# A change to a kernel

A Trainium2 kernel in raw Bass. Each change is traced through the code before it is run; then its result is given, and at the end why.

## The inputs

From the reference program:

~~~python
kernel_name = 'mk_gnn_ffn_d1_gnn_r32_d41fe6'
~~~

The reference program's inputs, by name, type and shape:

~~~text
x: float32 [96, 1024]
src: int32 [1536]
dst: int32 [1536]
edge_type_5: int32 [1536]
L0_gnn_edge_type_weights: float32 [4]
L0_gnn_wq: float32 [1024, 1024]
L0_gnn_bq: float32 [1024]
L0_gnn_wk: float32 [1024, 1024]
L0_gnn_bk: float32 [1024]
L0_gnn_wv: float32 [1024, 1024]
L0_gnn_bv: float32 [1024]
L0_gnn_wiq: float32 [1024, 1024]
L0_gnn_biq: float32 [1024]
L0_gnn_wik: float32 [1024, 1024]
L0_gnn_bik: float32 [1024]
L0_gnn_wiv: float32 [1024, 1024]
L0_gnn_biv: float32 [1024]
L0_gnn_wo: float32 [1024, 1024]
L0_gnn_bo: float32 [1024]
L0_ffn_W1: float32 [8, 1024, 128]
L0_ffn_b1: float32 [8, 128]
L0_ffn_W2: float32 [8, 128, 1024]
L0_ffn_b2: float32 [8, 1024]
L0_ffn_Wr: float32 [1024, 8]
L0_ffn_br: float32 [8]
~~~

## The kernel

This version passes the check below. Lines that stand in the diff are not repeated here, as marked.

~~~python
from contextlib import ExitStack
import concourse.bass as bass
from concourse import mybir
# ... lines 4 to 9 stand in the diff
P = 128
N = 96
D = 1024
KT = D // P
HEADS = 16
HD = D // HEADS
EDGES = 1536
EC = EDGES // P
EXPERTS = 8
TYPES = 4
EPS = 1e-5
SCALE = 1.0 / HD ** 0.5
# ... lines 22 to 35 stand in the diff
            return ctx.enter_context(nc.sbuf_tensor(name, shape, dt))
        def bank(name):
# ... lines 38 to 91 stand in the diff
        tw = sb("tw", [N, 4, TYPES])
        smax = sb("smax", [N, 4, 4])
        ssum = sb("ssum", [N, 4, 4])
        sinv = sb("sinv", [N, 4, 4])
        logit = sb("logit", [N, EXPERTS])
        top = sb("top", [N, 8])
        ntop = sb("ntop", [N, 1])
# ... lines 99 to 118 stand in the diff
        squared = sem("squared")
# ... lines 120 to 126 stand in the diff
        rows_ready = sem("rows_ready")
        keys_done = sem("keys_done")
        keys_out = sem("keys_out")
        codes_ready = sem("codes_ready")
# ... lines 131 to 175 stand in the diff
            pool.memset(mean_w[:, :], 1.0 / D).then_inc(const_done, 1)
            pool.memset(ones[:, :], 1.0).then_inc(const_done, 1)
            pool.memset(mhalf[:, :], -0.5).then_inc(const_done, 1)
            pool.memset(ident[:, :], 0.0).then_inc(pool_step, 1)
            pool.memset(later[:, :], 1.0).then_inc(pool_step, 1)
            pool.wait_ge(pool_step, 2)
            pool.affine_select(out=ident[:, :], in_=ident[:, :], compare_op=ALU.not_equal, fill=1.0, base=0,
                               pattern=[[-1, P]], channel_multiplier=1).then_inc(const_done, 1)
            pool.affine_select(out=later[:, :], in_=later[:, :], compare_op=ALU.is_gt, fill=0.0, base=0,
                               pattern=[[1, P]], channel_multiplier=-1).then_inc(const_done, 1)
            pool.iota(iota_i[:, :], pattern=[[1, N]], base=0, channel_multiplier=0).then_inc(pool_step, 1)
            pool.iota(key_w_i[:, :], pattern=[[0, P]], base=N, channel_multiplier=1 - N).then_inc(pool_step, 1)
            pool.wait_ge(pool_step, 4)
# ... lines 189 to 204 stand in the diff
            act.dma_start(ecol[:, :, :], edge_cols).then_inc(edges_landed, 16)
# ... lines 206 to 236 stand in the diff
            def then(ins):
# ... lines 238 to 245 stand in the diff
                return bias[:, m, PER * p:PER * (p + 1)].unsqueeze(2).to_broadcast([P, PER, N])
            rstd_pair = rstd[:, :].unsqueeze(1).to_broadcast([P, PER, N])
# ... lines 248 to 273 stand in the diff
            dve.tensor_tensor(code[:, :], code[:, :], ecol_f[:, 2, :], ALU.add).then_inc(codes_ready, 1)
# ... lines 275 to 313 stand in the diff
                                      ALU.is_equal, ALU.add, accum_out=dup[:, 0, c:c + 1])
                then(dve.scalar_tensor_tensor(same[:, P * c:P * (c + 1)], keys[:, P * c:P * (c + 1)],
                                              key_col[:, c:c + 1], later[:, :], ALU.is_equal, ALU.mult,
                                              accum_out=dup[:, 1, c:c + 1]))
            def one_hot_sources():
                then(dve.tensor_tensor(dup[:, 0], dup[:, 0], dup[:, 1], ALU.add))
                then(dve.scalar_tensor_tensor(dup[:, 1], dup[:, 0], float(P), ecol_f[:, 0, :], ALU.mult, ALU.add))
                dve.tensor_tensor(src_hot[:, :, :], iota_f[:, :].unsqueeze(1).to_broadcast([P, EC, N]),
                                  dup[:, 1, :].unsqueeze(2).to_broadcast([P, EC, N]), ALU.is_equal)\
                    .then_inc(src_ready, 1)
            def build_mask():
                dve.wait_ge(tw_ready, 1)
                then(dve.scalar_tensor_tensor(tw[:, 1, :], tw[:, 0, :], 0.0, tw[:, 3, :], ALU.max, ALU.add))
                dve.wait_ge(cells_done, 1)
                then(dve.scalar_tensor_tensor(cell_t[:, :], aux[3][0:N, 0:N], 0.0, ident[0:N, 0:N],
                                              ALU.is_equal, ALU.mult))
                then(dve.scalar_tensor_tensor(cell[:, :], cell_t[:, :], float(TYPES), aux[3][0:N, 0:N],
                                              ALU.mult, ALU.add))
                then(dve.tensor_scalar(mask[:, :], cell[:, :], 0.0, ABSENT, ALU.is_equal, ALU.mult))
                for t in range(TYPES):
                    then(dve.tensor_scalar(cell_t[:, :], cell[:, :], float(t + 1), tw[:, 1, t:t + 1],
                                           ALU.is_equal, ALU.mult))
# ... lines 336 to 342 stand in the diff
                dve.wait_ge(scores_out, g + 1)
                then(dve.tensor_reduce(smax[:, g], s, axis=AX_X, op=ALU.max))
                dve.tensor_tensor(s, s, smax[:, g].unsqueeze(2).to_broadcast([N, 4, N]), ALU.subtract)\
# ... lines 346 to 367 stand in the diff
            scores(1)
            evacuate(17)
            normalise(0)
            scores(2)
            evacuate(18)
            normalise(1)
            scores(3)
# ... lines 375 to 466 stand in the diff
            pe.wait_ge(const_done, 7)
            pe.wait_ge(part_ready, 1)
            nc.tensor.matmul(stat[:, 0:N], mean_w[:, :], part[:, 0], start=True, stop=True).then_inc(mean_done, 1)
            for i in range(WARM_2):
                nc.tensor.matmul(acc[ACC - 1][:, :], warm[:, 0:P], warm[:, :], start=True, stop=True)
# ... lines 472 to 485 stand in the diff
            for c in range(EC):
                last = nc.tensor.matmul(aux[3][0:N, 0:N], src_hot[:, c], dst_hot[:, c],
# ... lines 488 to 494 stand in the diff
                last = nc.tensor.matmul(aux[g][0:N, N * i:N * (i + 1)], q2[s:s + HD, h // 2], k2[s:s + HD, h // 2],
                                        start=True, stop=True)
# ... lines 497 to 562 stand in the diff
    import numpy as np
# ... lines 564 to 596 stand in the diff
~~~

## The check

Each version is built for the chip and then run in the instruction-level simulator with its race detector on. The run must end, and the outputs must be finite and agree with the reference within bounds. A version can fail by a data race, a semaphore race, a deadlock, NaN or inf, wrong values, a read of memory that it has not written, or a refusal by the build. The simulator fills memory that was never written with NaN and refuses most reads of bytes that still belong to an earlier tile.

## Change 1, to the kernel above

~~~diff
--- before.py
+++ after.py
@@ -4,6 +4,7 @@
 ALU = mybir.AluOpType
 ACT = mybir.ActivationFunctionType
 F32 = mybir.dt.float32
+F32R = mybir.dt.float32r
 BF16 = mybir.dt.bfloat16
 I32 = mybir.dt.int32
 AX_X = mybir.AxisListType.X
@@ -22,14 +23,20 @@
 ABSENT = -1.0e30
 WQ, WK, WIQ, WIK, WV, WIV, WO, W1, W2 = range(9)
 MATS = 9
+STATIONARY = 5
 PER = 2
-CPM = KT // PER
+HALF = D // 2
+KG = KT // 2
+CPM = 4
 CHUNKS = MATS * CPM
-RING = 16
+NAT = STATIONARY * CPM
+FIRST_SPLIT = NAT + CPM
+RING = 10
+PARTS = 4
 WARM = 11
 WARM_2 = 4
 ACC = 3
-def gnn_ffn_kernel(nc, xT, weights, cols, edge_cols, edge_rows, type_weights, br, b2, out):
+def gnn_ffn_kernel(nc, xT, x, weights, cols, edge_cols, edge_rows, type_weights, bo, b1, br, b2, out):
     ctx = ExitStack()
     with ctx:
         def sb(name, shape, dt=F32):
@@ -38,54 +45,64 @@
             return ctx.enter_context(nc.psum_tensor(name, [P, 512], F32))
         def sem(name):
             return ctx.enter_context(nc.semaphore(name))
-        ring = sb("ring", [P, RING, PER, KT, P])
-        x_sb = sb("x_sb", [P, KT, N])
+        ring = sb("ring", [P, RING, KG, HALF])
+        w_hi = sb("w_hi", [P, PARTS, KG, HALF], F32R)
+        w_lo = sb("w_lo", [P, PARTS, KG, HALF], F32R)
         xc = sb("xc", [P, KT, N])
-        sq = sb("sq", [P, KT, N])
         q = sb("q", [P, KT, N])
         k = sb("k", [P, KT, N])
         q2 = sb("q2", [P, KT, N])
         k2 = sb("k2", [P, KT, N])
-        v, v2 = q, k
-        v2n = sb("v2n", [N, KT, P])
-        prob = sb("prob", [N, 4, 4, N])
-        probT = sb("probT", [N, 4, 4, N])
-        ao = sb("ao", [P, KT, N])
-        x1 = sb("x1", [P, KT, N])
-        early = sb("early", [P, 2, KT, N])
-        hid = early[:, 0]
-        res = early[:, 1]
-        gate_diag = sb("gate_diag", [N, EXPERTS, N])
-        part = sb("part", [P, 4, N])
+        x_sb, sq = q2, k2
+        v = q
+        ao = k
+        xnT = q
+        a_hi = sb("a_hi", [P, KT, N], F32R)
+        a_lo = sb("a_lo", [P, KT, N], F32R)
+        g_hi = sb("g_hi", [P, KT, N], F32R)
+        g_lo = sb("g_lo", [P, KT, N], F32R)
+        v2n = sb("v2n", [N, HEADS, HD])
+        prob = sb("prob", [P, 4, 4, N])
+        probT = sb("probT", [P, 4, 4, N])
+        x1_all = sb("x1_all", [P, D])
+        x1 = x1_all[0:N, :]
+        hid_all = sb("hid_all", [P, D])
+        hid = hid_all[0:N, :]
+        res = v2n[:, :, :].rearrange("p h d -> p (h d)")
+        b1_all = sb("b1_all", [P, D])
+        b1_sb = b1_all[0:N, :]
+        stats = sb("stats", [N, 2, 6])
+        moments = sb("moments", [N, 2])
+        part = sb("part", [P, 2, N])
         rstd = sb("rstd", [P, N])
-        rscr = sb("rscr", [P, N])
-        rstd_n = sb("rstd_n", [N, 1])
-        rscr_n = sb("rscr_n", [N, 1])
-        cols_sb = sb("cols_sb", [P, 8 + EXPERTS, 8])
-        bias = cols_sb[:, 0:8, :]
-        wr = cols_sb[:, 8:16, :]
-        b2_sb = sb("b2_sb", [EXPERTS, D])
+        rscr_n = sb("rscr_n", [N, 2])
+        rstd_n = sb("rstd_n", [N, 2])
+        rdiag = sb("rdiag", [N, N])
+        cols_sb = sb("cols_sb", [P, 6 + EXPERTS, 8])
+        bias = cols_sb[:, 0:6, :]
+        wr = cols_sb[:, 6:14, :]
+        b2_sb = prob[0:EXPERTS, :, :, :].rearrange("p g h n -> p (g h n)")[:, 0:D]
         br_sb = sb("br_sb", [N, EXPERTS])
         ident = sb("ident", [P, P])
         mean_w = sb("mean_w", [P, P])
-        ones = sb("ones", [P, P])
-        mhalf = sb("mhalf", [P, N])
+        ones = sb("ones", [N, P])
+        mhalf = sb("mhalf", [N, 1])
         ecol = sb("ecol", [P, 3, EC], I32)
         ecol_f = sb("ecol_f", [P, 3, EC])
-        erow = prob[0:2, :, :, :].rearrange("p g h n -> p (g h n)").bitcast(I32)
-        erow_b = v2n[0:2, :, :].rearrange("p t d -> p (t d)").bitcast(BF16)[:, 0:EDGES]
+        erow = probT[0:2, :, :, :].rearrange("p g h n -> p (g h n)").bitcast(I32)
+        erow_b = v2n[0:2, :, :].rearrange("p h d -> p (h d)").bitcast(BF16)[:, 0:EDGES]
         key_w = sb("key_w", [2, P], BF16)
         key_w_i = sb("key_w_i", [2, P], I32)
-        keys = early[:, :, :, :].rearrange("p a t n -> p (a t n)")
+        keys = prob[:, :, :, :].rearrange("p g h n -> p (g h n)")
         key_col = sb("key_col", [P, EC])
-        later = sb("later", [P, P])
-        same = x1[:, :, :].rearrange("p t n -> p (t n)").bitcast(BF16)
+        later = x1_all[:, 0:P]
+        same = k2[:, :, :].rearrange("p t n -> p (t n)").bitcast(BF16)
         dup = sb("dup", [P, 2, EC])
         code = sb("code", [P, EC])
-        iota_i = sb("iota_i", [P, N], I32)
-        iota_f = sb("iota_f", [P, N])
-        src_hot = sb("src_hot", [P, EC, N], BF16)
-        dst_hot = sb("dst_hot", [P, EC, N], BF16)
+        iota_i = x1_all[:, P:P + N].bitcast(I32)
+        iota_f = x1_all[:, P + N:P + 2 * N]
+        src_hot = k2[:, :, :].rearrange("p t n -> p (t n)").bitcast(BF16)[:, 0:EC * N].rearrange("p (c n) -> p c n", c=EC)
+        dst_hot = hid_all[:, :].bitcast(BF16)[:, 0:EC * N].rearrange("p (c n) -> p c n", c=EC)
         cell = sb("cell", [N, N])
         cell_t = sb("cell_t", [N, N])
         mask = sb("mask", [N, N])
@@ -99,20 +116,24 @@
         gate = sb("gate", [N, EXPERTS])
         gsum = sb("gsum", [N, 2])
         gateT = sb("gateT", [EXPERTS, N])
-        warm = sb("warm", [P, 512], BF16)
+        warm = b1_all[:, 0:256].bitcast(BF16)
         acc = [bank(f"acc{i}") for i in range(ACC)]
         aux = [bank(f"aux{i}") for i in range(4)]
         stat = bank("stat")
         w_landed = [sem(f"w_landed{i}") for i in range(RING)]
         x_landed = sem("x_landed")
+        xn_landed = sem("xn_landed")
         cols_landed = sem("cols_landed")
         edges_landed = sem("edges_landed")
         rows_landed = sem("rows_landed")
         small_landed = sem("small_landed")
+        b2_landed = sem("b2_landed")
         const_done = sem("const_done")
         warm_ready = sem("warm_ready")
         chunk_done = sem("chunk_done")
         evac = sem("evac")
+        hi_done = sem("hi_done")
+        lo_done = sem("lo_done")
         part_ready = sem("part_ready")
         mean_done = sem("mean_done")
         centered = sem("centered")
@@ -120,7 +141,10 @@
         sq_ready = sem("sq_ready")
         var_done = sem("var_done")
         var_out = sem("var_out")
-        rstd_ready = sem("rstd_ready")
+        rstd_n_ready = sem("rstd_n_ready")
+        rdiag_ready = sem("rdiag_ready")
+        rstd_done = sem("rstd_done")
+        xb_ready = sem("xb_ready")
         step = sem("step")
         pool_step = sem("pool_step")
         act_step = sem("act_step")
@@ -131,45 +155,67 @@
         src_ready = sem("src_ready")
         dst_ready = sem("dst_ready")
         cells_done = sem("cells_done")
-        cells_out = sem("cells_out")
         tw_ready = sem("tw_ready")
         scores_done = sem("scores_done")
         scores_out = sem("scores_out")
+        prob_ready = sem("prob_ready")
         exped = sem("exped")
-        prob_ready = sem("prob_ready")
         prob_normed = sem("prob_normed")
         probT_done = sem("probT_done")
         probT_out = sem("probT_out")
-        v2n_done = sem("v2n_done")
         v2n_out = sem("v2n_out")
         heads_done = sem("heads_done")
-        ao_out = sem("ao_out")
+        ao_ready = sem("ao_ready")
+        ao_hi = sem("ao_hi")
+        ao_lo = sem("ao_lo")
+        x1_ready = sem("x1_ready")
+        normed = sem("normed")
+        xnT_done = sem("xnT_done")
+        xn_hi = sem("xn_hi")
+        xnT_out = sem("xnT_out")
+        xn_lo = sem("xn_lo")
         logits_done = sem("logits_done")
         logits_ready = sem("logits_ready")
         gate_exped = sem("gate_exped")
         gate_ready = sem("gate_ready")
         gateT_done = sem("gateT_done")
         gateT_out = sem("gateT_out")
-        diag_ready = sem("diag_ready")
-        gate_rows_done = sem("gate_rows_done")
-        scaled = sem("scaled")
+        hid_ready = sem("hid_ready")
         gelu_done = sem("gelu_done")
-        hid_ready = sem("hid_ready")
+        weighed = sem("weighed")
+        hidT_done = sem("hidT_done")
+        hid_hi = sem("hid_hi")
+        hid_lo = sem("hid_lo")
+        res_ready = sem("res_ready")
         stored = sem("stored")
         block = ctx.enter_context(nc.Block())
         def half(t, p):
             return t[:, PER * p:PER * (p + 1), :]
+        def quad(t, i):
+            return t[:, KG * i:KG * (i + 1), :]
+        def cut(t, i):
+            return t[:, HALF * i:HALF * (i + 1)]
+        def quad_psum(b):
+            return b[:, 0:KG * N].rearrange("p (t n) -> p t n", t=KG)
+        nat_bank = {(m, h): [acc[0], acc[1], acc[2], stat][2 * (m % 2 == 0) + h] for m in (WIV, WO, W1, W2) for h in (0, 1)}
+        def chunk_of(c):
+            return c // CPM, c % CPM // 2, c % 2
         @block.sync
         def _(sp):
             sp.dma_start(x_sb[:, :, :], xT).then_inc(x_landed, 16)
             for c in range(CHUNKS):
                 if c >= RING:
-                    sp.wait_ge(chunk_done, c - RING + 1)
+                    old = c - RING
+                    if old < FIRST_SPLIT:
+                        sp.wait_ge(chunk_done, old + 1)
+                    else:
+                        sp.wait_ge(lo_done, old - FIRST_SPLIT + 1)
                 sp.dma_start(ring[:, c % RING], weights[c]).then_inc(w_landed[c % RING], 16)
-            for p in range(CPM):
-                sp.wait_ge(evac, CPM * W2 + p + 1)
-                sp.dma_start(out[:, PER * p:PER * (p + 1), :], half(res, p)).then_inc(stored, 16)
-            sp.wait_ge(stored, 16 * CPM)
+            for i in range(3):
+                sp.wait_ge(res_ready, i + 1)
+                lo, hi = (0, HALF, 3 * HALF // 2, D)[i:i + 2]
+                sp.dma_start(out[:, lo:hi], res[:, lo:hi]).then_inc(stored, 16)
+            sp.wait_ge(stored, 16 * 3)
         @block.gpsimd
         def _(pool):
             pool.memset(warm[:, :], 0.0).then_inc(warm_ready, 1)
@@ -189,16 +235,17 @@
             pool.tensor_copy(key_w[:, :], key_w_i[:, :]).then_inc(const_done, 1)
             pool.tensor_copy(iota_f[:, :], iota_i[:, :]).then_inc(const_done, 1)
             pool.wait_ge(const_done, 7)
-            pool.wait_ge(var_out, 2)
-            pool.tensor_tensor(rstd[:, :], rscr[:, :], mhalf[:, :], ALU.pow).then_inc(rstd_ready, 1)
+            pool.wait_ge(var_out, 1)
+            pool.tensor_tensor(rstd_n[:, 0:1], rscr_n[:, 0:1], mhalf[:, :], ALU.pow).then_inc(rstd_n_ready, 1)
             pool.wait_ge(codes_ready, 1)
             for c in range(EC):
                 last = pool.tensor_scalar(dst_hot[:, c], iota_f[:, :], ecol_f[:, 1, c:c + 1], code[:, c:c + 1],
                                           ALU.is_equal, ALU.mult)
             last.then_inc(dst_ready, 1)
-            pool.wait_ge(var_out, 4)
-            pool.tensor_tensor(rstd_n[:, :], rscr_n[:, :], mhalf[0:N, 0:1], ALU.pow).then_inc(rstd_ready, 1)
-            pool.tensor_tensor(rstd[:, :], rscr[:, :], mhalf[:, :], ALU.pow).then_inc(rstd_ready, 1)
+            pool.wait_ge(xn_landed, 32)
+            pool.tensor_tensor(x1[:, :], x1[:, :], hid[:, :], ALU.add).then_inc(xb_ready, 1)
+            pool.wait_ge(var_out, 2)
+            pool.tensor_tensor(rstd_n[:, 1:2], rscr_n[:, 1:2], mhalf[:, :], ALU.pow).then_inc(rstd_n_ready, 1)
         @block.scalar
         def _(act):
             act.dma_start(cols_sb[:, :, :], cols).then_inc(cols_landed, 16)
@@ -206,31 +253,64 @@
             act.dma_start(erow[:, :], edge_rows).then_inc(rows_landed, 16)
             act.dma_start(tw[:, 0, :], type_weights.to_broadcast([N, TYPES])).then_inc(small_landed, 16)
             act.dma_start(br_sb[:, :], br.to_broadcast([N, EXPERTS])).then_inc(small_landed, 16)
-            act.dma_start(b2_sb[:, :], b2).then_inc(small_landed, 16)
             act.wait_ge(centered, 2)
             act.activation(sq[:, :, :], xc[:, :, :], ACT.Square).then_inc(squared, 1)
-            act.wait_ge(small_landed, 48)
+            for i in range(3):
+                act.wait_ge(keys_done, i + 1)
+                act.copy(keys[:, 512 * i:512 * (i + 1)], aux[i][:, :]).then_inc(keys_out, 1)
+            act.wait_ge(small_landed, 32)
             act.activation(tw[:, 1, :], tw[:, 0, :], ACT.Abs).then_inc(act_step, 1)
             act.wait_ge(act_step, 1)
             act.activation(tw[:, 2, :], tw[:, 1, :], ACT.Exp, scale=-1.0).then_inc(act_step, 1)
             act.wait_ge(act_step, 2)
             act.activation(tw[:, 3, :], tw[:, 2, :], ACT.Ln, bias=1.0).then_inc(tw_ready, 1)
-            for i in range(3):
-                act.wait_ge(keys_done, i + 1)
-                act.copy(keys[:, 512 * i:512 * (i + 1)], aux[i][:, :]).then_inc(keys_out, 1)
+            act.wait_ge(cells_done, 1)
+            act.dma_start(x1[:, :], x).then_inc(xn_landed, 16)
+            act.dma_start(hid[:, :], bo.to_broadcast([N, D])).then_inc(xn_landed, 16)
+            act.dma_start(b1_sb[:, :], b1.to_broadcast([N, D])).then_inc(small_landed, 16)
+            def split_hi(c):
+                act.wait_ge(w_landed[c % RING], 16 * (c // RING + 1))
+                if c - PARTS >= FIRST_SPLIT:
+                    act.wait_ge(chunk_done, c - PARTS + 1)
+                act.copy(w_hi[:, c % PARTS], ring[:, c % RING]).then_inc(hi_done, 1)
+            def softmax_exp(g):
+                act.wait_ge(prob_ready, g + 1)
+                act.activation(prob[0:N, g], prob[0:N, g], ACT.Exp).then_inc(exped, 1)
+            def gelu(i):
+                act.wait_ge(hid_ready, i + 1)
+                act.activation(cut(hid, i), cut(hid, i), ACT.Gelu).then_inc(gelu_done, 1)
+            def hidden_hi(i):
+                act.wait_ge(hidT_done, i + 1)
+                act.copy(quad(g_hi, i), quad_psum(aux[i])).then_inc(hid_hi, 1)
             for g in range(4):
-                act.wait_ge(prob_ready, g + 1)
-                act.activation(prob[:, g], prob[:, g], ACT.Exp).then_inc(exped, 1)
+                softmax_exp(g)
+            for c in range(24, 28):
+                split_hi(c)
             for g in range(4):
                 act.wait_ge(probT_done, g + 1)
-                act.copy(probT[:, g], aux[g][0:N, 0:4 * N].rearrange("p (h n) -> p h n", h=4)).then_inc(probT_out, 1)
-            act.wait_ge(centered, 4)
-            act.activation(sq[:, :, :], xc[:, :, :], ACT.Square).then_inc(squared, 1)
+                act.copy(probT[0:N, g], aux[g][0:N, 0:4 * N].rearrange("p (h n) -> p h n", h=4)).then_inc(probT_out, 1)
+            act.dma_start(b2_sb, b2).then_inc(b2_landed, 16)
+            for i in range(2):
+                act.wait_ge(ao_ready, i + 1)
+                act.copy(quad(a_hi, i), quad(ao, i)).then_inc(ao_hi, 1)
+            for c in range(28, 31):
+                split_hi(c)
+            for i in range(2):
+                act.wait_ge(xnT_done, i + 1)
+                act.copy(quad(a_hi, i), quad_psum(aux[i])).then_inc(xn_hi, 1)
+            for i in range(2):
+                act.copy(quad(xnT, i), quad_psum(aux[i])).then_inc(xnT_out, 1)
+            split_hi(31)
             act.wait_ge(logits_ready, 1)
             act.activation(gate[:, :], logit[:, :], ACT.Exp, bias=ntop[:, :]).then_inc(gate_exped, 1)
-            for e in range(EXPERTS):
-                act.wait_ge(scaled, e // PER + 1)
-                act.activation(hid[:, e], hid[:, e], ACT.Gelu, bias=bias[:, 7, e:e + 1]).then_inc(gelu_done, 1)
+            split_hi(32)
+            split_hi(33)
+            gelu(0)
+            split_hi(34)
+            hidden_hi(0)
+            gelu(1)
+            split_hi(35)
+            hidden_hi(1)
         @block.vector
         def _(dve):
             steps = [0]
@@ -238,8 +318,6 @@
                 steps[0] += 1
                 ins.then_inc(step, 1)
                 dve.wait_ge(step, steps[0])
-            def rows(ap, shape):
-                return ap.to_broadcast(shape)
             def pair(c):
                 return acc[c % ACC][:, 0:PER * N].rearrange("p (t n) -> p t n", t=PER)
             def biases(m, p):
@@ -248,26 +326,15 @@
             dve.wait_ge(x_landed, 16)
             dve.tensor_reduce(part[:, 0], x_sb[:, :, :].rearrange("p t n -> p n t"), axis=AX_X, op=ALU.add)\
                 .then_inc(part_ready, 1)
-            def center(x, base):
-                dve.wait_ge(mean_done, base + 1)
-                for i in range(2):
-                    dve.tensor_tensor(xc[:, 4 * i:4 * i + 4], x[:, 4 * i:4 * i + 4],
-                                      stat[:, 0:N].unsqueeze(1).to_broadcast([P, 4, N]), ALU.subtract)\
-                        .then_inc(centered, 1)
-            def sum_squares(n):
-                dve.wait_ge(squared, n)
-                dve.tensor_reduce(part[:, 1], sq[:, :, :].rearrange("p t n -> p n t"), axis=AX_X, op=ALU.add)\
-                    .then_inc(sq_ready, 1)
-            center(x_sb, 0)
-            sum_squares(1)
-            dve.wait_ge(var_done, 1)
-            dve.tensor_scalar(rscr[:, :], stat[:, 128:128 + N], EPS, None, ALU.add).then_inc(var_out, 2)
-            dve.wait_ge(cols_landed, 16)
-            dve.wait_ge(centered, 2)
-            then(dve.tensor_tensor(x_sb[:, :, :], x_sb[:, :, :],
-                                   bias[:, 6, :].unsqueeze(2).to_broadcast([P, KT, N]), ALU.add))
+            dve.wait_ge(mean_done, 1)
+            for i in range(2):
+                dve.tensor_tensor(quad(xc, i), quad(x_sb, i), stat[:, 0:N].unsqueeze(1).to_broadcast([P, KG, N]),
+                                  ALU.subtract).then_inc(centered, 1)
             dve.wait_ge(rows_landed, 16)
-            dve.tensor_copy(erow_b[:, :], erow[:, :]).then_inc(rows_ready, 1)
+            dve.tensor_copy(erow_b, erow).then_inc(rows_ready, 1)
+            dve.wait_ge(squared, 1)
+            dve.tensor_reduce(part[:, 1], sq[:, :, :].rearrange("p t n -> p n t"), axis=AX_X, op=ALU.add)\
+                .then_inc(sq_ready, 1)
             dve.wait_ge(edges_landed, 16)
             then(dve.tensor_copy(ecol_f[:, :, :], ecol[:, :, :]))
             then(dve.tensor_scalar(code[:, :], ecol_f[:, 2, :], 0.0, float(TYPES), ALU.is_equal, ALU.mult))
@@ -275,39 +342,25 @@
             then(dve.scalar_tensor_tensor(key_col[:, :], ecol_f[:, 0, :], float(N), ecol_f[:, 1, :],
                                           ALU.mult, ALU.add))
             then(dve.memset(dup[:, :, :], 0.0))
+            dve.wait_ge(var_done, 1)
+            dve.tensor_scalar(rscr_n[:, 0:1], stat[0:N, 128:129], EPS, None, ALU.add).then_inc(var_out, 1)
+            dve.wait_ge(rstd_n_ready, 1)
+            dve.tensor_scalar(rdiag[:, :], ident[0:N, 0:N], rstd_n[:, 0:1], None, ALU.mult).then_inc(rdiag_ready, 1)
+            dve.wait_ge(rstd_done, 1)
+            then(dve.tensor_copy(rstd[:, :], stat[:, 256:256 + N]))
+            dve.wait_ge(cols_landed, 16)
             def evacuate(c):
                 m, p = c // CPM, c % CPM
                 dve.wait_ge(chunk_done, c + 1)
                 if m in (WQ, WK, WV):
-                    if c == 0:
-                        dve.wait_ge(rstd_ready, 1)
                     to = {WQ: q, WK: k, WV: v}[m]
                     b = {WQ: 0, WK: 1, WV: 4}[m]
                     then(dve.tensor_tensor(half(to, p), pair(c), rstd_pair, ALU.mult))
                     dve.tensor_tensor(half(to, p), half(to, p), biases(b, p), ALU.add).then_inc(evac, 1)
-                elif m in (WIQ, WIK, WIV):
-                    to = {WIQ: q2, WIK: k2, WIV: v2}[m]
-                    b = {WIQ: 2, WIK: 3, WIV: 5}[m]
+                else:
+                    to = {WIQ: q2, WIK: k2}[m]
+                    b = {WIQ: 2, WIK: 3}[m]
                     dve.tensor_tensor(half(to, p), pair(c), biases(b, p), ALU.add).then_inc(evac, 1)
-                elif m == WO:
-                    dve.tensor_tensor(half(x1, p), pair(c), half(x_sb, p), ALU.add).then_inc(evac, 1)
-                    dve.wait_ge(evac, c + 1)
-                    ins = dve.tensor_tensor(part[:, 2] if p else part[:, 0], x1[:, 2 * p], x1[:, 2 * p + 1], ALU.add)
-                    if p:
-                        then(ins)
-                        ins = dve.tensor_tensor(part[:, 0], part[:, 0], part[:, 2], ALU.add)
-                    if p == CPM - 1:
-                        ins.then_inc(part_ready, 1)
-                    else:
-                        then(ins)
-                elif m == W1:
-                    if p == 0:
-                        dve.wait_ge(rstd_ready, 3)
-                    dve.tensor_tensor(half(hid, p), pair(c), rstd_pair, ALU.mult).then_inc(evac, 1)
-                    dve.wait_ge(evac, c + 1)
-                    dve.engine_nop().then_inc(scaled, 1)
-                else:
-                    dve.tensor_tensor(half(res, p), pair(c), half(x1, p), ALU.add).then_inc(evac, 1)
             def count_later(c):
                 if c < EC - 1:
                     dve.tensor_scalar(same[:, P * (c + 1):], keys[:, P * (c + 1):], key_col[:, c:c + 1], 0.0,
@@ -336,7 +389,7 @@
                     then(dve.tensor_tensor(mask[:, :], mask[:, :], cell_t[:, :], ALU.add))
             def scores(g):
                 dve.wait_ge(scores_done, g // 2 + 1)
-                s = prob[:, g]
+                s = prob[0:N, g]
                 dve.scalar_tensor_tensor(s, aux[g][0:N, 0:4 * N].rearrange("p (h n) -> p h n", h=4), SCALE,
                                          mask[:, :].unsqueeze(1).to_broadcast([N, 4, N]), ALU.mult, ALU.add)\
                     .then_inc(scores_out, 1)
@@ -346,22 +399,26 @@
                     .then_inc(prob_ready, 1)
             def normalise(g):
                 dve.wait_ge(exped, g + 1)
-                s = prob[:, g]
+                s = prob[0:N, g]
                 then(dve.tensor_reduce(ssum[:, g], s, axis=AX_X, op=ALU.add))
                 then(dve.reciprocal(sinv[:, g], ssum[:, g]))
                 dve.tensor_tensor(s, s, sinv[:, g].unsqueeze(2).to_broadcast([N, 4, N]), ALU.mult)\
                     .then_inc(prob_normed, 1)
+            def split_lo(c):
+                dve.wait_ge(hi_done, c - FIRST_SPLIT + 1)
+                dve.tensor_tensor(w_lo[:, c % PARTS], ring[:, c % RING], w_hi[:, c % PARTS].bitcast(F32),
+                                  ALU.subtract).then_inc(lo_done, 1)
             for c in range(CPM * WV):
                 evacuate(c)
-                if 1 <= c <= 6:
-                    if c == 1:
+                if 2 <= c <= 7:
+                    if c == 2:
                         dve.wait_ge(keys_out, 3)
                         dve.wait_ge(const_done, 7)
-                    count_later(2 * c - 2)
-                    count_later(2 * c - 1)
-                if c == 7:
+                    count_later(2 * c - 4)
+                    count_later(2 * c - 3)
+                if c == 8:
                     one_hot_sources()
-                if c == 10:
+                if c == 12:
                     build_mask()
             evacuate(16)
             scores(0)
@@ -375,92 +432,125 @@
             evacuate(19)
             normalise(2)
             normalise(3)
-            for c in range(20, 24):
-                evacuate(c)
-            for i in range(2):
-                dve.wait_ge(v2n_done, i + 1)
-                dve.tensor_copy(v2n[:, 4 * i:4 * i + 4], acc[i][0:N, :].rearrange("p (t d) -> p t d", t=4))\
+            for c in range(24, 28):
+                split_lo(c)
+            for i in range(2):
+                dve.wait_ge(chunk_done, 23 + i)
+                dve.tensor_copy(v2n[:, 8 * i:8 * i + 8], nat_bank[WIV, i][0:N, :].rearrange("p (h d) -> p h d", h=8))\
                     .then_inc(v2n_out, 1)
             for i in range(2):
                 dve.wait_ge(heads_done, i + 1)
-                dve.tensor_copy(ao[:, 4 * i:4 * i + 4], aux[i][:, 0:4 * N].rearrange("p (t n) -> p t n", t=4))\
-                    .then_inc(ao_out, 1)
-            for c in range(24, 28):
-                evacuate(c)
-            center(x1, 1)
-            sum_squares(2)
-            dve.wait_ge(var_done, 2)
-            dve.tensor_scalar(rscr_n[:, :], stat[0:N, 256:257], EPS, None, ALU.add).then_inc(var_out, 1)
-            dve.tensor_scalar(rscr[:, :], stat[:, 128:128 + N], EPS, None, ALU.add).then_inc(var_out, 1)
+                dve.tensor_tensor(quad(ao, i), quad_psum(aux[i]),
+                                  bias[:, 5, KG * i:KG * (i + 1)].unsqueeze(2).to_broadcast([P, KG, N]), ALU.add)\
+                    .then_inc(ao_ready, 1)
+                dve.wait_ge(ao_ready, i + 1)
+                dve.wait_ge(ao_hi, i + 1)
+                dve.tensor_tensor(quad(a_lo, i), quad(ao, i), quad(a_hi, i).bitcast(F32), ALU.subtract)\
+                    .then_inc(ao_lo, 1)
+            split_lo(28)
+            split_lo(29)
+            for i in range(2):
+                if i == 0:
+                    dve.wait_ge(xb_ready, 1)
+                dve.wait_ge(chunk_done, 27 + i)
+                dve.tensor_tensor(cut(x1, i), nat_bank[WO, i][0:N, :], cut(x1, i), ALU.add).then_inc(x1_ready, 1)
+                dve.wait_ge(x1_ready, i + 1)
+                then(dve.bn_stats(stats[:, i, :], cut(x1, i)))
+                if i == 0:
+                    split_lo(30)
+            then(dve.bn_aggr(moments[:, :], stats[:, :, :]))
+            dve.tensor_scalar(rscr_n[:, 1:2], moments[:, 1:2], EPS, None, ALU.add).then_inc(var_out, 1)
+            dve.wait_ge(rstd_n_ready, 2)
+            for i in range(2):
+                dve.tensor_scalar(cut(hid, i), cut(x1, i), moments[:, 0:1], rstd_n[:, 1:2], ALU.subtract, ALU.mult)\
+                    .then_inc(normed, 1)
+            for i in range(2):
+                dve.wait_ge(xn_hi, i + 1)
+                dve.tensor_tensor(quad(a_lo, i), quad_psum(aux[i]), quad(a_hi, i).bitcast(F32), ALU.subtract)\
+                    .then_inc(xn_lo, 1)
+            split_lo(31)
             dve.wait_ge(logits_done, 1)
             dve.wait_ge(small_landed, 48)
-            dve.wait_ge(rstd_ready, 2)
-            then(dve.scalar_tensor_tensor(logit[:, :], aux[2][0:N, 0:EXPERTS], rstd_n[:, :], br_sb[:, :],
-                                          ALU.mult, ALU.add))
+            then(dve.tensor_tensor(logit[:, :], aux[2][0:N, 0:EXPERTS], br_sb[:, :], ALU.add))
             then(dve.max(top[:, :], logit[:, :]))
             dve.tensor_scalar(ntop[:, :], top[:, 0:1], -1.0, None, ALU.mult).then_inc(logits_ready, 1)
-            evacuate(28)
-            evacuate(29)
             dve.wait_ge(gate_exped, 1)
             then(dve.scalar_tensor_tensor(gate[:, :], logit[:, :], top[:, 1:2], gate[:, :], ALU.is_ge, ALU.mult))
             then(dve.tensor_reduce(gsum[:, 0:1], gate[:, :], axis=AX_X, op=ALU.add))
             then(dve.reciprocal(gsum[:, 1:2], gsum[:, 0:1]))
             dve.tensor_scalar(gate[:, :], gate[:, :], gsum[:, 1:2], None, ALU.mult).then_inc(gate_ready, 1)
-            dve.wait_ge(gate_ready, 1)
-            dve.tensor_tensor(gate_diag[:, :, :], ident[0:N, 0:N].unsqueeze(1).to_broadcast([N, EXPERTS, N]),
-                              gate[:, :].unsqueeze(2).to_broadcast([N, EXPERTS, N]), ALU.mult)\
-                .then_inc(diag_ready, 1)
             dve.wait_ge(gateT_done, 1)
             dve.tensor_copy(gateT[:, :], aux[3][0:EXPERTS, 0:N]).then_inc(gateT_out, 1)
-            def weigh(p):
-                dve.wait_ge(gelu_done, PER * (p + 1))
-                if p == 0:
-                    dve.wait_ge(gate_rows_done, 1)
-                rows_ = aux[p // 2][:, 0:4 * N].rearrange("p (t n) -> p t n", t=4)
-                dve.tensor_tensor(half(hid, p), half(hid, p), rows_[:, PER * (p % 2):PER * (p % 2) + PER], ALU.mult)\
-                    .then_inc(hid_ready, 1)
+            split_lo(32)
+            def hidden(i):
+                dve.wait_ge(chunk_done, 31 + i)
+                dve.tensor_tensor(cut(hid, i), nat_bank[W1, i][0:N, :], cut(b1_sb, i), ALU.add).then_inc(hid_ready, 1)
+            def weigh(i):
+                dve.wait_ge(gelu_done, i + 1)
+                dve.tensor_tensor(cut(hid, i).rearrange("p (e j) -> p e j", e=4),
+                                  cut(hid, i).rearrange("p (e j) -> p e j", e=4),
+                                  gate[:, 4 * i:4 * i + 4].unsqueeze(2).to_broadcast([N, 4, P]), ALU.mult)\
+                    .then_inc(weighed, 1)
+            def hidden_lo(i):
+                dve.wait_ge(hid_hi, i + 1)
+                dve.tensor_tensor(quad(g_lo, i), quad_psum(aux[i]), quad(g_hi, i).bitcast(F32), ALU.subtract)\
+                    .then_inc(hid_lo, 1)
+            split_lo(33)
+            hidden(0)
             weigh(0)
-            evacuate(30)
+            hidden_lo(0)
+            hidden(1)
             weigh(1)
-            evacuate(31)
-            weigh(2)
-            weigh(3)
-            for c in range(32, 36):
-                evacuate(c)
+            split_lo(34)
+            hidden_lo(1)
+            split_lo(35)
+            for i in range(3):
+                dve.wait_ge(chunk_done, 35 + (i > 0))
+                lo, hi = (0, HALF, 3 * HALF // 2, D)[i:i + 2]
+                h = int(i > 0)
+                dve.tensor_tensor(res[:, lo:hi], nat_bank[W2, h][0:N, lo - HALF * h:hi - HALF * h], x1[:, lo:hi], ALU.add)\
+                    .then_inc(res_ready, 1)
         @block.tensor
         def _(pe):
-            def chunk(c, rhs, ready, pieces=1):
+            def stationary_chunk(c, rhs, ready):
                 pe.wait_ge(w_landed[c % RING], 16 * (c // RING + 1))
                 if c >= ACC:
                     pe.wait_ge(evac, c - ACC + 1)
-                last = None
+                w = ring[:, c % RING].rearrange("p a b -> p (a b)").rearrange("p (t k j) -> p t k j", t=PER, k=KT)
                 for t in range(PER):
-                    first = True
-                    if c // CPM == W2:
-                        tile = PER * (c % CPM) + t
-                        nc.tensor.matmul(acc[c % ACC][:, N * t:N * (t + 1)], b2_sb[:, P * tile:P * (tile + 1)],
-                                         gateT[:, :], start=True, stop=False)
-                        first = False
                     for kt in range(KT):
                         if t == 0:
                             ready(kt)
-                        last = nc.tensor.matmul(acc[c % ACC][:, N * t:N * (t + 1)], ring[:, c % RING, t, kt],
-                                                rhs[:, kt], start=(first and kt == 0), stop=(kt == KT - 1))
+                        last = nc.tensor.matmul(acc[c % ACC][:, N * t:N * (t + 1)], w[:, t, kt],
+                                                rhs[:, kt], start=(kt == 0), stop=(kt == KT - 1))
                 last.then_inc(chunk_done, 1)
             def matrix(m, rhs, made_by):
                 def ready(kt):
                     if c == CPM * m and kt % PER == 0:
                         pe.wait_ge(evac, CPM * made_by + kt // PER + 1)
                 for c in range(CPM * m, CPM * (m + 1)):
-                    chunk(c, rhs, ready)
+                    stationary_chunk(c, rhs, ready)
             def nothing(kt):
                 pass
-            def statistics(n):
-                pe.wait_ge(sq_ready, n)
-                last = nc.tensor.matmul(stat[:, 128:128 + N], mean_w[:, :], part[:, 1], start=True, stop=True)
-                if n == 2:
-                    last = nc.tensor.matmul(stat[0:N, 256:257], part[:, 1], mean_w[:, 0:1], start=True, stop=True)
-                last.then_inc(var_done, 1)
+            def moving_chunk(c, lhsT, fresh=True):
+                m, kg, h = chunk_of(c)
+                pe.wait_ge(w_landed[c % RING], 16 * (c // RING + 1))
+                for i in range(KG):
+                    last = nc.tensor.matmul(nat_bank[m, h][0:N, :], lhsT[:, KG * kg + i], ring[:, c % RING, i],
+                                            start=(kg == 0 and i == 0), stop=(kg == 1 and i == KG - 1))
+                last.then_inc(chunk_done, 1)
+            def split_chunk(c, hi, lo, fresh=True):
+                m, kg, h = chunk_of(c)
+                pe.wait_ge(lo_done, c - FIRST_SPLIT + 1)
+                out_ = nat_bank[m, h][0:N, :]
+                for i in range(KG):
+                    kt = KG * kg + i
+                    nc.tensor.matmul(out_, hi[:, kt], w_hi[:, c % PARTS, i], start=(fresh and kg == 0 and i == 0),
+                                     stop=False)
+                    nc.tensor.matmul(out_, hi[:, kt], w_lo[:, c % PARTS, i], start=False, stop=False)
+                    last = nc.tensor.matmul(out_, lo[:, kt], w_hi[:, c % PARTS, i], start=False,
+                                            stop=(kg == 1 and i == KG - 1))
+                last.then_inc(chunk_done, 1)
             pe.wait_ge(warm_ready, 1)
             for i in range(WARM):
                 nc.tensor.matmul(acc[ACC - 1][:, :], warm[:, 0:P], warm[:, :], start=True, stop=True)
@@ -472,14 +562,18 @@
             def ready_centered(kt):
                 if kt % 4 == 0:
                     pe.wait_ge(centered, kt // 4 + 1)
-            chunk(0, xc, ready_centered)
-            statistics(1)
+            stationary_chunk(0, xc, ready_centered)
+            pe.wait_ge(sq_ready, 1)
+            nc.tensor.matmul(stat[0:N, 128:129], part[:, 1], mean_w[:, 0:1], start=True, stop=True).then_inc(var_done, 1)
+            stationary_chunk(1, xc, nothing)
+            pe.wait_ge(rdiag_ready, 1)
+            nc.tensor.matmul(stat[:, 256:256 + N], ones[:, :], rdiag[:, :], start=True, stop=True).then_inc(rstd_done, 1)
             pe.wait_ge(rows_ready, 1)
             for i in range(3):
                 nc.tensor.matmul(aux[i][:, :], key_w[:, :], erow_b[:, 512 * i:512 * (i + 1)],
                                  start=True, stop=True).then_inc(keys_done, 1)
-            for c in range(1, CPM * 2):
-                chunk(c, xc, nothing)
+            for c in range(2, CPM * 2):
+                stationary_chunk(c, xc, nothing)
             matrix(WIQ, q, WQ)
             pe.wait_ge(src_ready, 1)
             pe.wait_ge(dst_ready, 1)
@@ -488,7 +582,7 @@
                                         start=(c == 0), stop=(c == EC - 1))
             last.then_inc(cells_done, 1)
             matrix(WIK, k, WK)
-            chunk(16, xc, nothing)
+            stationary_chunk(16, xc, nothing)
             pe.wait_ge(evac, CPM * (WIK + 1))
             for h in range(HEADS):
                 g, i, s = 2 * (h // 8) + h % 2, (h % 8) // 2, HD * (h % 2)
@@ -497,66 +591,66 @@
                 if h % 8 == 7:
                     last.then_inc(scores_done, 1)
             for c in range(17, 20):
-                chunk(c, xc, nothing)
-            matrix(WIV, v, WV)
-            def transpose_probs(g):
+                stationary_chunk(c, xc, nothing)
+            pe.wait_ge(evac, 20)
+            for c in range(20, 23):
+                moving_chunk(c, v)
+            for g in range(4):
                 pe.wait_ge(prob_normed, g + 1)
                 for i in range(4):
-                    last = nc.tensor.transpose(aux[g][0:N, N * i:N * (i + 1)], prob[:, g, i], ident[0:N, 0:N])
+                    last = nc.tensor.transpose(aux[g][0:N, N * i:N * (i + 1)], prob[0:N, g, i], ident[0:N, 0:N])
                 last.then_inc(probT_done, 1)
-            for g in range(4):
-                transpose_probs(g)
-            for i in range(2):
-                pe.wait_ge(evac, CPM * WIV + 2 * i + 2)
-                if i == 0:
-                    pe.wait_ge(evac, CPM * WIV + 4)
-                for t in range(4):
-                    last = nc.tensor.transpose(acc[i][0:N, P * t:P * (t + 1)], v2[:, 4 * i + t], ident[:, :])
-                last.then_inc(v2n_done, 1)
+            moving_chunk(23, v)
             for i in range(2):
                 pe.wait_ge(v2n_out, i + 1)
-                if i == 0:
-                    pe.wait_ge(probT_out, 4)
+                pe.wait_ge(probT_out, 4)
                 for t in range(4):
                     for s in range(2):
                         h = 2 * (4 * i + t) + s
                         g, j = 2 * (h // 8) + h % 2, (h % 8) // 2
-                        last = nc.tensor.matmul(aux[i][HD * s:HD * (s + 1), N * t:N * (t + 1)],
-                                                v2n[:, 4 * i + t, HD * s:HD * (s + 1)], probT[:, g, j],
-                                                start=True, stop=True)
+                        last = nc.tensor.matmul(aux[i][HD * s:HD * (s + 1), N * t:N * (t + 1)], v2n[:, h],
+                                                probT[0:N, g, j], start=True, stop=True)
                 last.then_inc(heads_done, 1)
-            def ready_ao(kt):
-                if c == CPM * WO and kt % 4 == 0:
-                    pe.wait_ge(ao_out, kt // 4 + 1)
             for c in range(24, 28):
-                chunk(c, ao, ready_ao)
-            pe.wait_ge(part_ready, 2)
-            nc.tensor.matmul(stat[:, 0:N], mean_w[:, :], part[:, 0], start=True, stop=True).then_inc(mean_done, 1)
-            def ready_centered2(kt):
-                if kt % 4 == 0:
-                    pe.wait_ge(centered, kt // 4 + 3)
-            chunk(28, xc, ready_centered2)
+                if c in (24, 26):
+                    pe.wait_ge(ao_lo, (c - 24) // 2 + 1)
+                split_chunk(c, a_hi, a_lo)
+            for i in range(2):
+                pe.wait_ge(normed, i + 1)
+                for t in range(KG):
+                    kt = KG * i + t
+                    last = nc.tensor.transpose(aux[i][:, N * t:N * (t + 1)], hid[:, P * kt:P * (kt + 1)], ident[0:N, 0:N])
+                last.then_inc(xnT_done, 1)
+            for c in range(28, 30):
+                pe.wait_ge(xn_lo, 1)
+                split_chunk(c, a_hi, a_lo)
+            pe.wait_ge(xnT_out, 2)
             for kt in range(KT):
-                last = nc.tensor.matmul(aux[2][0:N, 0:EXPERTS], xc[:, kt], wr[:, kt], start=(kt == 0), stop=(kt == KT - 1))
+                last = nc.tensor.matmul(aux[2][0:N, 0:EXPERTS], xnT[:, kt], wr[:, kt], start=(kt == 0), stop=(kt == KT - 1))
             last.then_inc(logits_done, 1)
-            statistics(2)
-            chunk(29, xc, nothing)
-            chunk(30, xc, nothing)
+            pe.wait_ge(xn_lo, 2)
+            split_chunk(30, a_hi, a_lo)
+            split_chunk(31, a_hi, a_lo)
             pe.wait_ge(gate_ready, 1)
             nc.tensor.transpose(aux[3][0:EXPERTS, 0:N], gate[:, :], ident[0:N, 0:N]).then_inc(gateT_done, 1)
-            pe.wait_ge(diag_ready, 1)
-            for i in range(2):
-                last = nc.tensor.matmul(aux[i][:, 0:4 * N], ones[0:N, :],
-                                        gate_diag[:, 4 * i:4 * i + 4].rearrange("p e n -> p (e n)"), start=True, stop=True)
-            last.then_inc(gate_rows_done, 1)
-            chunk(31, xc, nothing)
             pe.wait_ge(gateT_out, 1)
-            pe.wait_ge(small_landed, 48)
-            def ready_hid(kt):
-                if c == CPM * W2 and kt % PER == 0:
-                    pe.wait_ge(hid_ready, kt // PER + 1)
-            for c in range(32, 36):
-                chunk(c, hid, ready_hid)
+            pe.wait_ge(b2_landed, 16)
+            for h in range(2):
+                nc.tensor.matmul(nat_bank[W2, h][0:N, :], gateT[:, :], cut(b2_sb, h), start=True, stop=False)
+            def hidden_transposed(i):
+                pe.wait_ge(weighed, i + 1)
+                for t in range(KG):
+                    kt = KG * i + t
+                    last = nc.tensor.transpose(aux[i][:, N * t:N * (t + 1)], hid[:, P * kt:P * (kt + 1)], ident[0:N, 0:N])
+                last.then_inc(hidT_done, 1)
+            hidden_transposed(0)
+            pe.wait_ge(hid_lo, 1)
+            split_chunk(32, g_hi, g_lo, fresh=False)
+            hidden_transposed(1)
+            split_chunk(33, g_hi, g_lo, fresh=False)
+            pe.wait_ge(hid_lo, 2)
+            split_chunk(34, g_hi, g_lo, fresh=False)
+            split_chunk(35, g_hi, g_lo, fresh=False)
 def kernel(x, src, dst, edge_type_5, L0_gnn_edge_type_weights, L0_gnn_wq, L0_gnn_bq, L0_gnn_wk, L0_gnn_bk, L0_gnn_wv,
            L0_gnn_bv, L0_gnn_wiq, L0_gnn_biq, L0_gnn_wik, L0_gnn_bik, L0_gnn_wiv, L0_gnn_biv, L0_gnn_wo, L0_gnn_bo,
            L0_ffn_W1, L0_ffn_b1, L0_ffn_W2, L0_ffn_b2, L0_ffn_Wr, L0_ffn_br):
@@ -564,33 +658,32 @@
     import concourse.bacc as bacc
     from concourse.bass_utils import run_bass_kernel_spmd
     a = np.asarray
-    def tiles(w_out_in):
-        w = a(w_out_in).reshape(CPM, PER, P, KT, P)
-        return w.transpose(0, 4, 1, 3, 2)
-    w1 = a(L0_ffn_W1).reshape(CPM, PER, KT, P, P).transpose(0, 3, 1, 2, 4)
-    w2 = a(L0_ffn_W2).reshape(EXPERTS, P, CPM, PER, P).transpose(2, 1, 3, 0, 4)
-    mats = [tiles(w) for w in (L0_gnn_wq, L0_gnn_wk, L0_gnn_wiq, L0_gnn_wik, L0_gnn_wv, L0_gnn_wiv, L0_gnn_wo)]
-    weights = np.ascontiguousarray(np.concatenate(mats + [w1, w2]))
-    xT = np.ascontiguousarray(a(x).T.reshape(KT, P, N).transpose(1, 0, 2))
-    biases = np.stack([a(b).reshape(8, P) for b in (L0_gnn_bq, L0_gnn_bk, L0_gnn_biq, L0_gnn_bik, L0_gnn_bv, L0_gnn_biv,
-                                                    L0_gnn_bo, L0_ffn_b1)])
+    def stationary(w_out_in):
+        return a(w_out_in).reshape(CPM, PER, P, KT, P).transpose(0, 4, 1, 3, 2).reshape(CPM, P, KG, HALF)
+    def moving(w_in_out):
+        return w_in_out.reshape(2, KG, P, 2, HALF).transpose(0, 3, 2, 1, 4).reshape(CPM, P, KG, HALF)
+    mats = [stationary(w) for w in (L0_gnn_wq, L0_gnn_wk, L0_gnn_wiq, L0_gnn_wik, L0_gnn_wv)]
+    mats += [moving(w) for w in (a(L0_gnn_wiv).T, a(L0_gnn_wo).T, a(L0_ffn_W1).transpose(1, 0, 2), a(L0_ffn_W2))]
+    biases = np.stack([a(b).reshape(8, P) for b in (L0_gnn_bq, L0_gnn_bk, L0_gnn_biq, L0_gnn_bik, L0_gnn_bv,
+                                                    L0_gnn_biv)])
     router = a(L0_ffn_Wr).reshape(KT, P, EXPERTS)
-    cols = np.ascontiguousarray(np.concatenate([biases.transpose(2, 0, 1), router.transpose(1, 0, 2)], axis=1))
     edges = np.stack([a(e) for e in (src, dst, edge_type_5)])
     arrays = {
-        "xT": xT,
-        "weights": weights,
-        "cols": cols,
+        "xT": np.ascontiguousarray(a(x).T.reshape(KT, P, N).transpose(1, 0, 2)),
+        "x": a(x),
+        "weights": np.ascontiguousarray(np.concatenate(mats)),
+        "cols": np.ascontiguousarray(np.concatenate([biases.transpose(2, 0, 1), router.transpose(1, 0, 2)], axis=1)),
         "edge_cols": np.ascontiguousarray(edges.reshape(3, EC, P).transpose(2, 0, 1)),
         "edge_rows": np.ascontiguousarray(edges[0:2]),
         "type_weights": a(L0_gnn_edge_type_weights).reshape(1, TYPES),
+        "bo": a(L0_gnn_bo).reshape(1, D),
+        "b1": a(L0_ffn_b1).reshape(1, D),
         "br": a(L0_ffn_br).reshape(1, EXPERTS),
-        "b2": np.ascontiguousarray(a(L0_ffn_b2)),
+        "b2": a(L0_ffn_b2),
     }
     nc = bacc.Bacc("TRN2", target_bir_lowering=False, num_devices=1)
     args = [nc.dram_tensor(n, v.shape, mybir.dt.from_np(v.dtype), kind="ExternalInput").ap() for n, v in arrays.items()]
-    args.append(nc.dram_tensor("outT", (P, KT, N), F32, kind="ExternalOutput").ap())
+    args.append(nc.dram_tensor("out", (N, D), F32, kind="ExternalOutput").ap())
     gnn_ffn_kernel(nc, *args)
     r = run_bass_kernel_spmd(nc, [arrays], core_ids=[0])
-    got = r.results[0]["outT"]
-    return np.ascontiguousarray(got.transpose(2, 1, 0).reshape(N, D))
+    return r.results[0]["out"]
~~~

### Trace

1. The diff, hunk by hunk.
 - Constants: RING 16 to 10, PARTS 4, `NAT`=20, `FIRST_SPLIT`=24.
 - Buffers: `w_hi`, `w_lo`, `a_*`, `g_*` in F32R; many aliases onto q, k, q2, k2, prob, probT, v2n, x1_all, hid_all, b1_all.
 - Semaphores: `hi_done`, `lo_done`, `xn_*`, `ao_*`, `b2_landed` and others are new; `cells_out`, `v2n_done` and the gate-row ones go.
 - SP: ring waits, three stores. Pool: pow on [N,1], x+bo. ACT: splits, copies, GELU. DVE: splits, bn_stats norm. PE: natural-layout matrices 5 to 8. Host: layouts.

2. Space, in bytes per partition. ring 81920; w_hi and w_lo 65536; xc, q, k, q2, k2 15360; a and g pairs 12288; v2n 4096; prob and probT 12288; x1_all, hid_all, b1_all 12288. That is 203776. The small tensors come to about 6800, giving about 210600 against about 212,800. It fits by about 2.2 KB, a little less with padding. PSUM is 3+4+1 = 8 banks.

3. Early aliases. `x_sb, sq = q2, k2`: x_sb is last read by the centering; q2 is first written by `evacuate(8)`, after `squared`, which itself followed `centered` 2. sq is read by the DVE reduce, whose `sq_ready` leads through PE to `var_done`, waited on by DVE before `same` is written there. `same` runs at c=2..7 (columns 0..11), and src_hot overwrites it at c=8, behind the `then` waits. PE reads src_hot before chunk 12, and `evacuate(12)`, the first k2 write, waits `chunk_done` 13. Closed, since PE completes matmuls in order.

4. Are `later`, `iota_f` and `dst_hot` overwritten early by the x and bo DMAs? ACT issues those after `act.wait_ge(cells_done, 1)`. The cell matmuls follow `src_ready` and `dst_ready`, hence every reader of `later` and `iota_f`, and they are themselves the readers of `dst_hot`. The warm-up reads of `warm` precede the cells on PE, so the b1 DMA is ordered too. keys in prob are read through c=7, before `scores(0)`; erow is consumed by DVE's copy into erow_b, and erow_b by the key matmuls, long before probT and v2n are written.

5. First normalisation. PE: chunk 0, variance into stat[0:N,128:129], chunk 1, then `rdiag_ready`. DVE: var_out 1, Pool pow, rdiag, `rstd_done`, and only then evacuate(0). Chunks 0 to 2 need no evac, so there is no cycle. `ones`[N,P] against a diagonal gives rstd[n] on all 128 partitions.

6. Ring, slot by slot. c=10 waits chunk_done 1; c=33 has old=23, chunk_done 24; c=34 has old=24, `lo_done` 1; c=35, lo_done 2. lo_done c follows hi_done c, so both ring readers have finished. `split_hi(28)` waits chunk_done 25, freeing slot 0 of w_hi; `split_lo(28)` follows hi_done 5, so w_lo slot 0 is free as well. `split_hi(35)` waits chunk_done 32, chunk 31. Closed.

7. Banks. WIV and W1 use acc0 and acc1; WO and W2 use acc2 and stat. Chunk 20 waits evac 20, so every acc bank is drained. Chunk 22 ends acc0, and DVE reads it at chunk_done 23; chunk 23 ends acc1 at 24. W1's acc0 comes after `v2n_out`, W2's acc2 and stat after the x1 adds (through `normed`). The b2 matmul starts each W2 bank and `fresh=False` keeps its bits, so b2 is not cleared.

8. Attention tail. v2n[:, h] with h=2(4i+t)+s lands in partitions 64s of tile 4i+t, matching the biv columns; adding biv after the softmax sum is equivalent, as rows sum to 1. The b2 DMA into prob follows probT_done 4, by which time PE has read all of prob. ao reuses k, last read by WIK.

9. Are waits circular at the end? ACT: splits 24-27, probT, ao_hi, 28-30, xn_hi, xnT, 31, gate exp, 32, 33, gelu(0), 34, hidden_hi(0), gelu(1), 35, hidden_hi(1). split_hi(30) needs chunk 26, which needs only lo_done 3 and ao_lo 2. DVE's split_lo(30) stands after the first x1 half (chunk 26). Chunk 29 needs lo_done 6; logits then run; chunk 31 needs lo_done 8, issued before DVE waits `logits_done`. gateT_done needs chunk 31 only. split_hi(34) needs chunk 30; hidden_hi(0) needs weighed 1; chunk 32 needs lo_done 9, already issued. hidden_hi(1) needs weighed 2, reached after gelu(1), and it needs chunk 32. split_hi(35) precedes hidden_hi(1) but needs only chunk 31. Chunk 35 gets lo_done 12. No cycle.

10. Second norm. Pool adds bo only after `xn_landed` 32, both DMAs; DVE waits `xb_ready`. bn_stats takes 512 columns per half, and bn_aggr's `then` covers moments. var_out 2 and rstd_n_ready 2 match. hid's bo was read before xb_ready, so overwriting it is ordered. xnT reuses q after chunk 23 has read it.

11. Are aux[0] and aux[1] safe there? ACT's second copy `act.copy(quad(xnT, i), quad_psum(aux[i]))` has no wait on DVE's xn_lo, which reads the same bank after xn_hi. Both are reads of unchanging bytes: no value depends on their order, and later PE writes wait for both `xnT_out` 2 and `xn_lo` 2. The Trainium skill's PSUM page does count ACT and DVE reads of one bank × quadrant as a collision on silicon. Whether the simulator's detector reports a pair of reads is not shown, so this stays open.

12. Operands and host. F32R tiles are all written as F32R by ACT or DVE, and the hi tiles are read back via bitcast(F32); each split matmul pairs F32R with F32R. `moving` gives (kg, h, P, KG, HALF), agreeing with `chunk_of`. Gate slices of 4 experts × 128 columns match W1's expert-major columns. hi·hi + hi·lo + lo·hi drops only lo·lo, a small term. The result slices 0-512, 512-768, 768-1024 read acc2 and then stat at the right offsets.

13. Semaphore sharing: small_landed 32 is waited before the third DMA is issued by the same queue; b2 has its own semaphore; `stored` reaches 48 from three stores.

14. Weighing: no wrong value, missing writer or cycle appears. The riskiest access is the paired ACT/DVE read of aux[0] in step 11. Its bytes are protected from later writes by `pe.wait_ge(xnT_out, 2)` and `pe.wait_ge(xn_lo, 2)`, but the bank overlap itself is not ordered. If that read pair is reported, the failure would be B; otherwise the version is expected to pass.

Verdict before the run: it passes the check (chance of passing: 64 in 100).

### Result

The version failed with a data race.

~~~text
PsumBankConflict: PSUM bank conflict (core 0): Activation READ(aux0) and the earlier DVE READ(aux0) both use PSUM bank 3, partitions 0-31, and nothing orders them: the earlier instruction is DVE instruction #129 and engine Activation is only synchronized with DVE instructions through #128.
Prior Instruction I-509 : DVE TensorTensor wait:S[xn_hi]>=1 out=[dt.float32r@a_lo_set:[[768, 128], [1, 384]]] in=[dt.float32@aux0_set:[[512, 128], [1, 384]], dt.float32@a_hi_set:[[768, 128], [1, 384]]] op=AluOpType.subtract  update:S[xn_lo]++1
Current Instruction I-227 : ACT TensorCopy out=[dt.float32@q_set:[[768, 128], [1, 384]]] in=[dt.float32@aux0_set:[[512, 128], [1, 384]]]  update:S[xnT_out]++1
~~~

## Trying a fix

Step 11 found this pair. ACT I-227, the xnT copy updating xnT_out, and DVE I-509, instruction #129, the subtraction updating xn_lo, both read aux0, bank 3, partitions 0-31. ACT is synchronized only through #128, so each copy must wait for its xn_lo.

~~~diff
--- before.py
+++ after.py
@@ -300,4 +300,5 @@
                 act.copy(quad(a_hi, i), quad_psum(aux[i])).then_inc(xn_hi, 1)
             for i in range(2):
+                act.wait_ge(xn_lo, i + 1)
                 act.copy(quad(xnT, i), quad_psum(aux[i])).then_inc(xnT_out, 1)
             split_hi(31)
~~~

Counts 1 and 2 of xn_lo come from the DVE reads of aux[0] and aux[1], so each ACT copy now follows the matching read. Both xn_hi copies stand before the new waits, and DVE needs nothing later from ACT to reach them, so no cycle forms. The hidden_lo reads already follow the only ACT read of their banks. The remaining risk is a fault in the router, GELU or W2 tail, or in the float32r numerics, that the stop concealed. Chance of passing: 82 in 100.

The patched version passed the check.

The run confirms that the added waits order both pairs of reads; it did not test the `aux[1]` wait alone, and the patched version was not run on a chip. The patch cures the fault and leaves the rest of the change in place. "must wait" is too strong: DVE waiting on `xnT_out` would also order them. "the only ACT read of their banks" is false: ACT also reads them for `keys`, `probT` and `xnT`.

## Why change 1 failed

The deciding rule is in the Trainium skill's PSUM page: two engines on one bank × quadrant at once collide, reads against reads included. Before the change no result in `aux` had readers on both ACT and DVE; the change added the pair. The fault could give wrong results on a chip too: that page measured ScalarE-read with VectorE-read raising `PSUM_COLLISION` and returning wrong data. Whether the two reads overlap in time in this kernel was not measured.

The trace in hindsight. Step 11 found the exact pair and then excused it: "Both are reads of unchanging bytes: no value depends on their order". Their order indeed does not matter, but their overlap does. The PSUM page it cites says that colliding readers mostly get wrong data, even where nobody writes. The step also left open whether the detector reports a pair of reads; the run shows that it does.

Its appeal to `pe.wait_ge(xnT_out, 2)` and `pe.wait_ge(xn_lo, 2)` protects only against later PE writes and says nothing about the two readers. The printed ACT loop has no wait on `xn_lo`, so the pair could be seen to be unordered before the run. Step 14 then put the pass ahead of a failure on that basis.

The total of step 2 and the slots of step 6 hold on recount. One clause of step 9 is false but harmless: "gateT_done needs chunk 31 only" leaves out `pe.wait_ge(gate_ready, 1)`, which DVE satisfies before its own wait on `gateT_done`. The patched version passed, so no second fault was hidden behind this one in the check.

To carry over. When a change lets two engines access the same PSUM bank and quadrant, look for waits that order every such pair of accesses, reads against reads included. Check each read separately: an order that puts an engine's first read of the bank before the other engine's access does not order its second. Unchanging bytes do not excuse the overlap.
